# A change to a kernel

A Trainium2 kernel in raw Bass. Each change is traced through the code before it is run; then its result is given, and at the end why.

## The inputs

From the reference program:

~~~python
kernel_name = 'mk_xattn_ffn_d1_seqx_r8_4cdfe2'
~~~

The reference program's inputs, by name, type and shape:

~~~text
x: float32 [8, 128, 128]
ctx_1024: float32 [8, 128, 128]
L0_xattn_igate_w: float32 [8, 384]
L0_xattn_igate_b: float32 [8]
L0_xattn_fgate_w: float32 [8, 384]
L0_xattn_fgate_b: float32 [8]
L0_xattn_ln_scale: float32 [128]
L0_ffn_expert_tokens: float32 [8, 128]
L0_ffn_W1: float32 [8, 128, 512]
L0_ffn_b1: float32 [8, 512]
L0_ffn_W2: float32 [8, 512, 512]
L0_ffn_b2: float32 [8, 512]
L0_ffn_W3: float32 [8, 512, 128]
L0_ffn_b3: float32 [8, 128]
~~~

## The kernel

This version passes the check below. Parts that the changes do not touch are left out, as marked.

~~~python
from collections import namedtuple
from contextlib import ExitStack
import numpy as np
import concourse.bass as bass
from concourse import mybir
F32 = mybir.dt.float32
F32R = mybir.dt.float32r
BF16 = mybir.dt.bfloat16
F16 = mybir.dt.float16
I32 = mybir.dt.int32
U32 = mybir.dt.uint32
ALU = mybir.AluOpType
ACT = mybir.ActivationFunctionType
AX = mybir.AxisListType
B, S, D = 8, 128, 128
NH = 8
DH = D // NH
BH = B * NH
NE = 8
HID = 512
MC = HID // 128
# ... lines 22 to 24 left out
EPS_LN = 1e-5
NEG = -1e38
MAIN = 320
CHUNKS = 9
GAP = 3 * 128 - MAIN
# ... lines 30 to 37 stand in the diff
ROUNDED = {1: (1, 3), 2: (0, 1, 2)}
LAYER = {1: slice(0, HID), 2: slice(HID, HID + MC * HID), 3: slice(HID + MC * HID, HID + MC * HID + MC * D)}
WCOLS = HID + MC * HID + MC * D
def build(nc, x, ctx, igw, igb, fgw, fgb, lns, et, W1, b1, W2, b2, W3, b3, out):
    es = ExitStack()
    with es:
        def sb(name, shape, dt=F32):
            return es.enter_context(nc.sbuf_tensor(name, shape, dt))
# ... lines 46 to 51 left out
        identf = sb("identf", [128, 128])
# ... lines 53 to 56 left out
        places = sb("places", [128, MAIN])
        iotab = sb("iotab", [128, 128], F16)
        hmask = sb("hmask", [128, NH])
        hpick = sb("hpick", [128, NH // 2])
        minus_half = sb("minus_half", [128, NH])
        tokval = sb("tokval", [128, B])
        padval = sb("padval", [128, NC // 3, 3])
        ebase = sb("ebase", [128, NE])
        zrow = sb("zrow", [128, D])
        ones64 = sb("ones64", [BH, S])
        onecol = sb("onecol", [128, 1])
# ... lines 68 to 77 stand in the diff
        ohk = sb("ohk", [128, B, 2, NE])
        maskb = sb("maskb", [128, B, NE], BF16)
        top = sb("top", [128, B, 8])
        topi = sb("topi", [128, B, 8], U32)
        rank_sb = sb("rank_sb", [128, B // 2, NE])
# ... lines 83 to 100 left out
        def at(name, shape, dt=F32):
            return attn.enter_context(nc.sbuf_tensor(name, shape, dt))
        xs = at("xs", [128, B, D])
        cs_in = at("cs_in", [128, B, D])
        qn = at("qn", [128, B, D])
        qT = at("qT", [128, B, S])
# ... lines 107 to 110 left out
        ve1 = at("ve1", [128, B])
        rs1 = at("rs1", [128, B])
# ... lines 113 to 130 left out
        fgt = gt("fgt", [BH, S])
        nabs = gt("nabs", [BH, S])
        expn = gt("expn", [BH, S])
# ... lines 134 to 139 left out
        hn = qT[:, 0:4, :].rearrange("p (a i) d -> p a i d", i=2)
        hl = qT[:, 4:8, :].rearrange("p (a i) d -> p a i d", i=2)
        mark = ExitStack()
        wq = mark.enter_context(nc.sbuf_tensor("wq", [128, B * (BH * 2 + NH)], F32))
# ... lines 144 to 164 stand in the diff
        xg = sb("xg", [128, 2, 3, D])
        xhi = sb("xhi", [128, MAIN], F32R)
        xlo = sb("xlo", [128, MAIN], F32R)
        g1 = sb("g1", [128, MC, MAIN])
        g1h = sb("g1h", [128, MC, MAIN], F32R)
        g1l = sb("g1l", [128, MC, MAIN], F32R)
        g2 = sb("g2", [128, MC, MAIN])
        g2h = sb("g2h", [128, MC, MAIN], F32R)
        g2l = sb("g2l", [128, MC, MAIN], F32R)
        yT = sb("yT", [128, MAIN])
        ys = sb("ys", [128, 2, 3, D])
# ... lines 176 to 188 stand in the diff
        r_turn r_whi r_wlo r_ids r_bias r_gathered r_xT r_xhi r_xlo r_l1 r_gelu1 r_g1h r_g1l
        r_l2 r_gelu2 r_g2h r_g2l r_l3 r_yT r_y r_ys r_added
# ... lines 191 to 210 left out
            return bank[(2 * b + half) % 3]
        arg_bank = bank[3:5]
# ... lines 213 to 224 stand in the diff
        def chosen(x, b):
            if b < B - 2:
                return qm_flat[:, MAIN * (6 * x + b):MAIN * (6 * x + b + 1)]
            return dec_flat[:, MAIN * (2 * x + b - 6):MAIN * (2 * x + b - 5)]
# ... lines 229 to 233 left out
        def _(sp):
# ... lines 235 to 238 left out
            for i in range(2):
                sp.dma_start(cs_in[:, i * half:(i + 1) * half, :],
                             ctx[i * half:(i + 1) * half].rearrange("b s d -> s b d")).then_inc(ctx_in[i], 16)
            for lo, rows, src in ((0, NE * MC, b1.rearrange("e (m p) -> (e m) p", p=128)),
# ... lines 243 to 249 stand in the diff
                    sp.wait_ge(s.rh_zero, 4)
                    for q in range(3):
                        sp.wait_ge(s.part_done, q + 1)
                        sp.dma_start(RH[3 * NH + q:3 * NH + q + 1, :, :], parts[BH:128, q, :]).then_inc(s.max_in, 16)
                    sp.wait_ge(s.lt_ones, 1)
                    for b in range(1, B):
                        sp.dma_start(LT[0:3 * NH, b, :], parts[NH * b:NH * b + NH, :, :]).then_inc(s.lt1_in if b == 1 else s.lt_in, 16)
                    sp.wait_ge(s.max_in, 16 * 3)
                    sp.wait_ge(s.lt_in, 16 * (B - 2))
                sp.dma_start(wraw[:, e, 0:HID], W1[e]).then_inc(w_in[e], 16)
                sp.dma_start(wraw[:, e, HID:HID + MC * HID].rearrange("p (k n) -> p k n", k=MC),
# ... lines 261 to 274 stand in the diff
            sp.wait_ge(s.added, 48 * NE)
        @block.gpsimd
        def _(pool):
            g = nc.gpsimd
            g.memset(onesb[:], 1.0).then_inc(s.ones_done, 1)
# ... lines 280 to 327 left out
            for i in range(2):
                pool.wait_ge(ctx_in[i], 16)
                g.tensor_copy(v1[:, 4 * i:4 * i + 4, :, 0:DH],
# ... lines 331 to 337 stand in the diff
                   allow_small_or_imprecise_dtypes=True).then_inc(s.iota_done, 1)
            g.iota(iotab[:], pattern=[[1, 128]], base=0, channel_multiplier=0,
                   allow_small_or_imprecise_dtypes=True).then_inc(s.iota_done, 1)
            g.iota(tokval[:], pattern=[[S, B]], base=-2 * T, channel_multiplier=1,
                   allow_small_or_imprecise_dtypes=True).then_inc(s.iota_done, 1)
            g.iota(padval[:], pattern=[[0, NC // 3], [128, 3]], base=-T, channel_multiplier=1,
# ... lines 344 to 363 stand in the diff
                    g.tensor_scalar(ohb[:, 2 * b + n, :], iotab[:], rf[:, b, n:n + 1], None, ALU.is_equal)\
                        .then_inc(s.onehots_pool, 1)
                    g.tensor_scalar(oha[:, 2 * b + n, :], iotab[:, 0:NC], cf[:, b, n:n + 1], tokval[:, b:b + 1],
                                    ALU.is_equal, ALU.mult).then_inc(s.onehots_pool, 1)
            def place_tokens(step):
# ... lines 369 to 381 left out
                else:
# ... lines 383 to 394 left out
                    pool.wait_ge(s.listing_pool, 9)
                    g.tensor_scalar(cf[:, 0:4, :], slf[:, 0:4, :], ROUND, -ROUND, ALU.add, ALU.add)\
                        .then_inc(s.listing_pool, 1)
                    pool.wait_ge(s.listing_pool, 10)
                    g.tensor_scalar(minus_row[:], cf[:, 0:4, :], -128.0, None, ALU.mult).then_inc(s.listing_pool, 1)
# ... lines 400 to 416 stand in the diff
                if e >= 4:
                    pool.wait_ge(s.xT_ps, e - 1)
                for c in range(3):
                    n = min(128, MAIN - 128 * c)
# ... lines 421 to 476 left out
        def _(act):
# ... lines 478 to 495 left out
            for src, ready, dst, done in ((bank[6], s.cT_ps, cT, s.cT_done), (bank[7], s.cT_ps, cT, s.cT_done),
                                          (bank[3], s.qT_ps, qT, s.qT_done), (bank[4], s.qT_ps, qT, s.qT_done)):
                i = 0 if src is bank[6] or src is bank[3] else 1
                act.wait_ge(ready, 4 * i + 4)
                a.activation(dst[:, 4 * i:4 * i + 4, :], src[:].rearrange("p (b t) -> p b t", t=S), ACT.Copy).then_inc(done, 1)
            act.wait_ge(s.hpick_done, 1)
# ... lines 502 to 510 stand in the diff
            act.wait_ge(s.mld_done, 1)
            a.activation(em[:], mld[:], ACT.Exp, scale=-1.0).then_inc(s.em_done, 1)
# ... lines 513 to 519 left out
            def weights_hi(e, layer, pieces=range(MC)):
# ... lines 521 to 524 left out
                done = (s.whi1_done, s.whi2_done, s.whi3_done)[layer - 1]
# ... lines 526 to 528 left out
            def decay(b):
                if b >= 2:
                    act.wait_ge(s.pv_ps, b - 1)
                for half in range(2):
# ... lines 533 to 547 stand in the diff
                act.wait_ge(s.selv_done, b // 2 + 1)
                a.activation(chosen(0, b), places[:], ACT.Abs, bias=selv[:, 0, b:b + 1], scale=-1.0).then_inc(s.sel_abs, 1)
                act.wait_ge(s.sel_abs, b + 1)
                a.activation(chosen(0, b), chosen(0, b), ACT.Relu, bias=1.0, scale=-1.0).then_inc(s.sel0_act, 1)
            NP = B // 2
            weights_hi(0, 1)
# ... lines 554 to 569 stand in the diff
                    select_heads(3)
                elif j == 1:
# ... lines 572 to 588 stand in the diff
                    (s.l1_ps, s.gelu1_done, s.g1l_done, s.g1h_act, g1, g1h, 0),
                    (s.l2_ps, s.gelu2_done, s.g2l_done, s.g2h_act, g2, g2h, 32))[layer - 1]
                for m in ms:
                    bias = smt[:, col + MC * e + m:col + MC * e + m + 1]
# ... lines 593 to 652 left out
            with act.If(most > MAIN):
                with act.Fori(0, NE) as e:
# ... lines 655 to 657 left out
                    for c in range(STEPS):
                        for psd, done, dst, col in ((s.r_l1, s.r_gelu1, g1, 0), (s.r_l2, s.r_gelu2, g2, MC)):
                            act.wait_ge(psd, STEPS * e + c + 1)
                            for m in range(MC):
                                a.activation(dst[:, m, 0:REST], bank[m][:, 0:REST], ACT.Gelu,
                                             bias=rbias[:, col + m:col + m + 1]).then_inc(done, 1)
        @block.vector
        def _(dve):
            v = nc.vector
            for i in range(2):
# ... lines 668 to 673 left out
                dve.wait_ge(s.mv1_done, 4 * i + 4)
                v.tensor_scalar_add(ve1[:, 4 * i:4 * i + 4], mv1[:, 4 * i:4 * i + 4, 1], EPS_LN).then_inc(s.ve1_done, 1)
            for b in range(B):
                if b % 4 == 0:
# ... lines 678 to 683 stand in the diff
                v.tensor_scalar(qm[:, h, 4:8, :], bank[4][:].rearrange("p (b t) -> p b t", t=S), hpick[:, h:h + 1], None,
                                ALU.mult).then_inc(s.qm_dve, 1)
# ... lines 686 to 698 stand in the diff
            dve.wait_ge(s.const_zero, 6)
            v.tensor_tensor_scan(lsum[:], ones64[:], logf[:], 0.0, ALU.mult, ALU.add).then_inc(s.scan_done, 1)
            dve.wait_ge(s.scan_done, 1)
            v.scalar_tensor_tensor(out=um[0:BH, :], in0=pv_bank[0][0:BH, 0:S], scalar=gbias[0:BH, :], in1=lsum[:],
# ... lines 703 to 711 left out
            v.tensor_tensor(um1[:], um[:], parts[:, 0, :], ALU.subtract).then_inc(s.um_done, 1)
            dve.wait_ge(s.um_done, 2)
# ... lines 714 to 724 stand in the diff
            dve.wait_ge(s.emTe_done, 1)
# ... lines 726 to 740 left out
            def normalise(j):
# ... lines 742 to 758 left out
                dve.wait_ge(s.hn_done, j + 1)
                for i in range(2):
                    v.bn_stats(st2[:, p, i, :], hn[:, p, i, :]).then_inc(s.st2_done, 1)
                for i in range(2):
# ... lines 763 to 769 stand in the diff
            def rows_wanted(r):
                if r == 1:
                    rk = rank_sb[:, 2:4, :]
                    dve.wait_ge(s.rank_kept, 1)
                else:
                    rk = rank_cols(r).rearrange("p (i e) -> p i e", e=NE)
                    dve.wait_ge(s.rank_ps, r + 1)
                v.scalar_tensor_tensor(out=selv[:, :, 2 * r:2 * r + 2].rearrange("p x b -> p b x"), in0=rk[:, :, 0:2], scalar=1.0,
                                       in1=maskb[:, 2 * r:2 * r + 2, 0:2], op0=ALU.add, op1=ALU.mult).then_inc(s.selv_done, 1)
            def choose_rows(x, b):
                dve.wait_ge(s.selv_done, b // 2 + 1)
                v.tensor_scalar(chosen(x, b), places[:], selv[:, x, b:b + 1], None, ALU.is_equal).then_inc(s.sel_dve, 1)
            def place_tokens():
                quad = slice(4, 8)
                rk = rank_cols(2, 2).rearrange("p (i e) -> p i e", e=NE)
                dve.wait_ge(s.rank_ps, NP)
                v.tensor_scalar(beyond[:, 1], rk, float(MAIN), float(GAP), ALU.is_ge, ALU.mult).then_inc(s.listing_done, 1)
                dve.wait_ge(s.listing_done, 1)
                v.tensor_tensor(beyond[:, 1], beyond[:, 1], rk, ALU.add).then_inc(s.listing_done, 1)
                dve.wait_ge(s.listing_done, 2)
                v.tensor_tensor(place[:, 1], beyond[:, 1], ebase[:].unsqueeze(1).to_broadcast([128, 4, NE]), ALU.add)\
                    .then_inc(s.listing_done, 1)
                dve.wait_ge(s.listing_done, 3)
                v.tensor_tensor(placed[:, 1], ohk[:, quad, :, :], place[:, 1].unsqueeze(2).to_broadcast([128, 4, 2, NE]),
                                ALU.mult).then_inc(s.listing_done, 1)
                dve.wait_ge(s.listing_done, 4)
                v.tensor_reduce(sl[:, quad, :], placed[:, 1], axis=AX.X, op=ALU.add).then_inc(s.listing_done, 1)
                dve.wait_ge(s.listing_done, 5)
                v.tensor_scalar(slf[:, quad, :], sl[:, quad, :], 1.0 / 128, -63.5 / 128, ALU.mult, ALU.add)\
                    .then_inc(s.listing_done, 1)
                dve.wait_ge(s.listing_done, 6)
                v.tensor_scalar(cf[:, quad, :], slf[:, quad, :], ROUND, -ROUND, ALU.add, ALU.add)\
                    .then_inc(s.listing_done, 1)
                dve.wait_ge(s.listing_done, 7)
                v.scalar_tensor_tensor(out=rf[:, quad, :], in0=cf[:, quad, :], scalar=-128.0, in1=sl[:, quad, :],
                                       op0=ALU.mult, op1=ALU.add).then_inc(s.rf_done, 1)
            def onehots(b):
                dve.wait_ge(s.rf_done, 1)
                for n in range(2):
                    v.tensor_scalar(ohb[:, 2 * b + n, :], iotab[:], rf[:, b, n:n + 1], None, ALU.is_equal)\
# ... lines 810 to 866 stand in the diff
                if j >= 1:
                    normalise(j - 1)
                weigh(2 * j + 1)
                if j == 0:
# ... lines 871 to 890 stand in the diff
                    .then_inc(s.cnt_done, 1)
                dve.wait_ge(s.cnt_done, 1)
                v.tensor_reduce(cntf[:], cnt8[:], axis=AX.X, op=ALU.max).then_inc(s.cnt_done, 1)
# ... lines 894 to 928 left out
            def rows_y(e):
                if e >= 2:
                    dve.wait_ge(s.added, 48 * (e - 1))
                if e == NE - 1:
                    for c in range(3):
                        dve.wait_ge(s.y_ps, e + 1 + c)
                        v.tensor_copy(ys[:, e % 2, c, :], y_bank(e, c)[:, 128 * c:128 * c + D]).then_inc(s.ys_done, 1)
                    return
# ... lines 937 to 944 stand in the diff
                onehots(b)
# ... lines 946 to 1002 left out
        def _(pe):
            t = nc.tensor
            def keep_warm(n, scratch=bank[2]):
                for _ in range(n):
                    t.matmul(scratch[:], onesb[:], onesb[:].unsqueeze(1).to_broadcast([128, 4, 128]), start=True, stop=True)
# ... lines 1008 to 1032 left out
            for b in range(B):
                if b % 4 == 0:
# ... lines 1035 to 1046 stand in the diff
                    pe.wait_ge(s.qm_dve, 4)
                for half in range(2):
                    if 2 * b + half >= 3:
                        pe.wait_ge(s.cw_done, 2 * b + half - 2)
                    rows = slice(64 * half, 64 * half + 64)
                    t.matmul(qk_bank(b, half)[:].rearrange("p (h t) -> p h t", t=S), cT[rows, b, :], qm[rows, :, b, :],
                             start=True, stop=True).then_inc(s.qk_ps, 1)
            def exponents(b):
# ... lines 1055 to 1064 left out
                for half in range(2):
                    if b >= 1:
                        pe.wait_ge(s.dec_done, 2 * b + half - 1)
                    dst = arg_bank[half][:].rearrange("p (h t) -> p h t", t=S)
                    t.matmul(dst, LT[:, b, :], RH[:, NH * b + 4 * half:NH * b + 4 * half + 4, :], start=True, stop=False)
                    t.matmul(dst, identb[:], negb[:].unsqueeze(1).to_broadcast([128, 4, S]), start=False, stop=True)\
                        .then_inc(s.arg_ps, 1)
            def values(b):
                if b % 2 == 0 and b >= 4:
                    pe.wait_ge(s.hn_done, b // 2 - 1)
                if b % 4 == 0:
                    pe.wait_ge(s.v1_done, b // 4 + 2)
                for h in range(NH):
                    pe.wait_ge(s.cw_done, 2 * b + h // 4 + 1)
                    c = (DH + 1) * (NH * (b % 2) + h)
# ... lines 1080 to 1102 stand in the diff
                    pe.wait_ge(s.const_done, 7)
                if j == 2:
                    pe.wait_ge(s.dec_done, 2 * B)
# ... lines 1106 to 1118 stand in the diff
                pe.wait_ge(s.rank_kept, 1)
# ... lines 1120 to 1134 stand in the diff
            def lists(b):
                if b == 0:
# ... lines 1137 to 1141 left out
                for n in range(2 * b, 2 * b + 2):
                    last = t.matmul(lists_bank[:, 0:NC], ohb[:, n, :], oha[:, n, :],
                                    start=(n == 0), stop=(n == 2 * B - 1))
                if b == B - 1:
                    last.then_inc(s.lists_ps, 1)
            NP = B // 2
# ... lines 1148 to 1189 stand in the diff
                for c in range(3):
                    n = min(128, MAIN - 128 * c)
                    last = t.transpose(bank[5][:, 128 * c:128 * c + n], xg[0:n, e % 2, c, :], identf[0:n, 0:n])
                last.then_inc(s.xT_ps, 1)
            def product(dst, e, layer, m, ks, ahi, alo, ready=None, k0=0):
                p = e % 2
                n = 3 * k0
                for k in range(k0, ks):
                    if ready is not None:
                        ready(k)
                    for w, act_ in ((whi, ahi), (wlo, ahi), (whi, alo)):
                        last = t.matmul(dst, wcol(w, p, layer, k, m), act_(k), start=(n == 0), stop=(n == 3 * (1 if layer == 1 else MC) - 1))
# ... lines 1202 to 1210 left out
            def layer2(e):
                def ready(k):
# ... lines 1213 to 1313 left out
~~~

## The check

Each version is built for the chip and then run in the instruction-level simulator with its race detector on. The run must end, and the outputs must be finite and agree with the reference within bounds. A version can fail by a data race, a semaphore race, a deadlock, NaN or inf, wrong values, a read of memory that it has not written, or a refusal by the build. The simulator fills memory that was never written with NaN and refuses most reads of bytes that still belong to an earlier tile.

## Change 1, to the kernel above

~~~diff
--- before.py
+++ after.py
@@ -30,8 +30,9 @@
 PLACES = CHUNKS * 128
 RC = 2
 REST = RC * 128
-WARM = {"inputs": 8, "context": 6, "gate weights": 2, "gate scans": 8, "gate rows": 14}
+WARM = {"inputs": 8, "context": 6, "gate weights": 2, "gate rows": 14}
 PAD = 3 * 128
+LN_ORDER = ((0, 0), (1, 0), (0, 1), (1, 1), (0, 2), (1, 2), (0, 3), (1, 3))
 ROUND = 1.5 * 2.0 ** 23
 NC = NE * CHUNKS
 STEPS = (CHUNKS - 3) // RC
@@ -68,10 +69,14 @@
         gw = sb("gw", [48, 128])
         gwt = sb("gwt", [128, 48])
         sm = sb("sm", [72, 128])
-        ets = sb("ets", [NE, D])
-        etsum = sb("etsum", [NE, 1])
+        ets = sb("ets", [NE, 2, D])
+        etsum = sb("etsum", [NE, 2])
+        ett = sb("ett", [128, 2, NE])
+        sx = sb("sx", [128, B, NE])
+        std1 = sb("std1", [128, B])
+        epscol = sb("epscol", [128, 1])
         selv = sb("selv", [128, 2, B])
-        smt = sb("smt", [128, 80])
+        smt = sb("smt", [128, 72])
         gbias = sb("gbias", [128, 1])
         lnsb = sb("lnsb", [128, D])
         b3h = sb("b3h", [128, NE])
@@ -144,21 +149,20 @@
         mark.close()
         st2 = at("st2", [128, 2, 2, 6])
         mv2 = at("mv2", [128, B, 2])
-        ve2 = at("ve2", [128, B])
+        ln2 = at("ln2", [128, B])
         rs2 = at("rs2", [128, B])
         x2 = cs_in
         st3 = at("st3", [128, 2, 2, 6])
         mv3 = at("mv3", [128, B, 2])
-        ve3 = at("ve3", [128, B])
+        ln3 = at("ln3", [128, B])
         rs3 = at("rs3", [128, B])
-        nb3 = at("nb3", [128, B])
         xn = qn
-        x2T = at("x2T", [128, 2, S])
+        hT = at("hT", [128, 2, S])
         qm_flat = qm[:].rearrange("p h b t -> p (h b t)")
         dec_flat = dec[:].rearrange("p i h t -> p (i h t)")
         wc = dec_flat[:, 0:B * (BH * 2 + NH)]
         ohb = at("ohb", [128, 2 * B, 128], F16)
-        oha = at("oha", [128, 2 * B, NC], F16)
+        oha = dec_flat[:, 4 * MAIN:4 * MAIN + B * NC].bitcast(F16).rearrange("p (n c) -> p n c", c=NC)
         attn.close()
         whi.append(sb("whi1", [128, WCOLS], F32R))
         wlo.append(sb("wlo1", [128, WCOLS], F32R))
@@ -176,13 +180,13 @@
         bank = [es.enter_context(nc.psum_tensor(f"bank{i}", [128, 512], F32)) for i in range(8)]
         names = """
         gw_in gw_T gwt_done x_in0 x_in1 ctx_in0 ctx_in1 small_in bias_in w_in0 w_in1 w_in2 w_in3 w_in4 w_in5 w_in6 w_in7
-        ones_done const_zero const_done iota_done ve1_done rs1_done st1_done mv1_done qn_done sm_T smt_done b3h_done et_sum et_done
+        ones_done const_zero const_done iota_done ve1_done rs1_done st1_done mv1_done qn_done sm_T smt_done b3h_done et_done ett_ps ett_done sx_ps sx_done
         qT_ps cT_ps qT_done cT_done wq_zero wpad_done v1_done gates_ps
-        fgt_done nabs_done expn_done softplus_done logf_done scan_done mld_done um_done em_done
+        nabs_done softplus_done logf_done scan_done mld_done um_done em_done
         part_done emT_ps max_in lt0_in lt1_in lt_in emT_done emTe_done delta_done rh_done lt_ones
         hpick_done rh_zero qm_act qm_dve qk_ps arg_ps dec_done cw_done pv_ps den_done hn_done st2_done mv2_done
-        ve2_done rs2_done hl_done x2_done st3_done mv3_done ve3_done rs3_done nb3_done xn_done xnT_ps xnT_done score_ps
-        top_done topi_done oh_done mask_done rank_ps selv_done sel_abs sel0_act sel1_pool sel_dve rank_kept listing_pool listing_done
+        ln_done rs2_done hl_done x2_done st3_done mv3_done rs3_done xn_done xn_last hT_ps hT_done score_ps sum_done
+        top_done topi_done mask_done rank_ps selv_done sel_abs sel0_act sel_pool sel_dve rank_kept listing_pool listing_done
         rf_done onehots_pool onehots_dve lists_ps padterm_done ids_done cnt_done cnti_done
         xn_out x2_out gathered0 gathered1 whi1_done whi2_done whi3_done wlo1_done wlo2_done wlo3_done xT_ps xhi_done xlo_done l1_ps gelu1_done g1h_done
         g1l_done g1h_act g2h_act l2_ps gelu2_done g2h_done g2l_done l3_ps yT_done y_ps ys_done added
@@ -213,12 +217,10 @@
         pv_bank = bank[5:7]
         misc = bank[7]
         lists_bank = bank[5]
-        def xnT_bank(j):
-            return misc if j < B // 2 - 2 else bank[1]
+        def score_bank(j):
+            return misc if j < B // 2 - 2 else bank[1 if j == B // 2 - 2 else 0]
         def y_bank(e, c):
             return bank[6] if e < NE - 1 else bank[c]
-        def score_bank(j):
-            return misc if j < B // 2 - 2 else bank[2 if j == B // 2 - 2 else 0]
         def rank_cols(j, n=1):
             home = misc if j < 2 else bank[4]
             return home[:, 288 + 2 * NE * (j % 2):288 + 2 * NE * (j % 2 + n)]
@@ -243,7 +245,7 @@
                                   (32, NE * MC, b2.rearrange("e (m p) -> (e m) p", p=128)),
                                   (64, NE, b3)):
                 sp.dma_start(sm[lo:lo + rows, :], src).then_inc(s.small_in, 16)
-            sp.dma_start(ets[:], et).then_inc(s.small_in, 16)
+            sp.dma_start(ets[:, 0, :], et).then_inc(s.small_in, 16)
             sp.wait_ge(s.small_in, 16 * 4)
             for e in range(NE):
                 if e == 2:
@@ -261,14 +263,17 @@
                              W2[e].rearrange("(k p) n -> p k n", p=128)).then_inc(w_in[e], 16)
                 sp.dma_start(wraw[:, e, HID + MC * HID:].rearrange("p (k n) -> p k n", k=MC),
                              W3[e].rearrange("(k p) n -> p k n", p=128)).then_inc(w_in[e], 16)
-            sp.wait_ge(s.const_zero, 11)
+            sp.wait_ge(s.const_zero, 12)
             zeros = zrow[:].unsqueeze(1).to_broadcast([128, PAD // 128, D])
             sp.dma_start(xnd[T:T + PAD, :].rearrange("(c p) d -> p c d", p=128), zeros).then_inc(s.xn_out, 16)
             sp.dma_start(out[T:T + PAD, :].rearrange("(c p) d -> p c d", p=128), zeros).then_inc(s.x2_out, 16)
             for b in range(B):
                 sp.wait_ge(s.x2_done, b + 1)
                 sp.dma_start(out[b * S:(b + 1) * S, :], x2[:, b, :]).then_inc(s.x2_out, 16)
-                sp.wait_ge(s.xn_done, b + 1)
+                if b < B - 2:
+                    sp.wait_ge(s.xn_done, b + 1)
+                else:
+                    sp.wait_ge(s.xn_last, b - B + 3)
                 sp.dma_start(xnd[b * S:(b + 1) * S, :], xn[:, b, :]).then_inc(s.xn_out, 16)
             sp.wait_ge(s.x2_out, 16 * (B + 1))
             sp.wait_ge(s.xn_out, 16 * (B + 1))
@@ -331,7 +336,8 @@
                               cs_in[:, 4 * i:4 * i + 4, :].rearrange("p b (h c) -> p b h c", c=DH)).then_inc(s.v1_done, 1)
             g.memset(trib[:], 1.0).then_inc(s.const_zero, 1)
             g.memset(zrow[:], 0.0).then_inc(s.const_zero, 1)
-            pool.wait_ge(s.const_zero, 11)
+            g.memset(epscol[:], EPS_LN).then_inc(s.const_zero, 1)
+            pool.wait_ge(s.const_zero, 12)
             g.affine_select(out=trib[:], in_=trib[:], compare_op=ALU.is_gt, fill=0.0, base=0,
                             pattern=[[1, 128]], channel_multiplier=-1).then_inc(s.const_done, 1)
             g.iota(places[:], pattern=[[1, MAIN]], base=1, channel_multiplier=0,
@@ -344,20 +350,16 @@
                    allow_small_or_imprecise_dtypes=True).then_inc(s.iota_done, 1)
             g.iota(ebase[:], pattern=[[PLACES, NE]], base=0, channel_multiplier=0,
                    allow_small_or_imprecise_dtypes=True).then_inc(s.iota_done, 1)
-            def rsqrt(dst, src, wait, done, j):
-                pool.wait_ge(wait, j + 1)
-                g.tensor_tensor(dst[:, 2 * j:2 * j + 2], src[:, 2 * j:2 * j + 2], minus_half[:, 0:2], ALU.pow)\
-                    .then_inc(done, 1)
-            def negative_mean(j):
+            def norm2(j):
                 pool.wait_ge(s.rs3_done, j + 1)
                 for b in (2 * j, 2 * j + 1):
-                    g.tensor_scalar(nb3[:, b:b + 1], mv3[:, b, 0:1], rs3[:, b:b + 1], -1.0, ALU.mult, ALU.mult)\
-                        .then_inc(s.nb3_done, 1)
-            def choose_rows(b):
+                    g.tensor_scalar(xn[:, b, :], x2[:, b, :], mv3[:, b, 0:1], rs3[:, b:b + 1], ALU.subtract, ALU.mult)\
+                        .then_inc(s.xn_done, 1)
+            def choose_rows(x, b):
                 if b == 0:
                     pool.wait_ge(s.qk_ps, 2 * B)
                 pool.wait_ge(s.selv_done, b // 2 + 1)
-                g.tensor_scalar(chosen(1, b), places[:], selv[:, 1, b:b + 1], None, ALU.is_equal).then_inc(s.sel1_pool, 1)
+                g.tensor_scalar(chosen(x, b), places[:], selv[:, x, b:b + 1], None, ALU.is_equal).then_inc(s.sel_pool, 1)
             def onehots(b):
                 pool.wait_ge(s.listing_pool, 12)
                 for n in range(2):
@@ -400,17 +402,16 @@
                     pool.wait_ge(s.listing_pool, 11)
                     g.tensor_tensor(rf[:, 0:4, :], minus_row[:], sl[:, 0:4, :], ALU.add).then_inc(s.listing_pool, 1)
             NP = B // 2
-            for j in range(NP):
-                rsqrt(rs2, ve2, s.ve2_done, s.rs2_done, j)
-                if j == NP - 2:
-                    choose_rows(0)
-                    choose_rows(1)
-                if j == NP - 1:
-                    place_tokens(1)
-                rsqrt(rs3, ve3, s.ve3_done, s.rs3_done, j)
-                negative_mean(j)
-                if j == NP - 2:
-                    place_tokens(0)
+            norm2(0)
+            norm2(1)
+            choose_rows(1, 0)
+            choose_rows(1, 1)
+            choose_rows(1, 2)
+            choose_rows(1, 3)
+            norm2(2)
+            choose_rows(0, 5)
+            place_tokens(0)
+            place_tokens(1)
             for b in range(4):
                 onehots(b)
             def gather(e):
@@ -502,9 +503,11 @@
             for h in range(NH // 2):
                 a.activation(qm[:, h, 0:4, :], bank[3][:].rearrange("p (b t) -> p b t", t=S), ACT.Copy,
                              scale=hpick[:, h:h + 1]).then_inc(s.qm_act, 1)
-            act.wait_ge(s.nabs_done, 1)
-            a.activation(expn[:], nabs[:], ACT.Exp).then_inc(s.expn_done, 1)
-            act.wait_ge(s.expn_done, 1)
+            act.wait_ge(s.ett_ps, 2)
+            a.activation(ett[:].rearrange("p n e -> p (n e)"), misc[:, 200:216], ACT.Copy).then_inc(s.ett_done, 1)
+            act.wait_ge(s.nabs_done, 2)
+            a.activation(expn[:], nabs[:], ACT.Exp).then_inc(s.softplus_done, 1)
+            act.wait_ge(s.softplus_done, 1)
             a.activation(nabs[:], expn[:], ACT.Ln, bias=onecol[0:BH, :]).then_inc(s.softplus_done, 1)
             act.wait_ge(s.delta_done, 1)
             select_heads(0)
@@ -533,15 +536,17 @@
                     act.wait_ge(s.arg_ps, 2 * b + half + 1)
                     a.activation(dec[:, b % 2, half * 4:half * 4 + 4, :],
                                  arg_bank[half][:].rearrange("p (h t) -> p h t", t=S), ACT.Exp).then_inc(s.dec_done, 1)
-            def keep_x2T(j):
-                act.wait_ge(s.xnT_ps, j + 1)
-                a.activation(x2T[:], xnT_bank(j)[:, 0:2 * S].rearrange("p (i t) -> p i t", t=S), ACT.Copy)\
-                    .then_inc(s.xnT_done, 1)
-            def norm2(j):
-                act.wait_ge(s.nb3_done, 2 * j + 2)
-                for b in (2 * j, 2 * j + 1):
-                    a.activation(xn[:, b, :], x2[:, b, :], ACT.Identity, bias=nb3[:, b:b + 1], scale=rs3[:, b:b + 1])\
-                        .then_inc(s.xn_done, 1)
+            def keep_hT(j):
+                act.wait_ge(s.hT_ps, j + 1)
+                a.activation(hT[:], score_bank(j)[:, 0:2 * S].rearrange("p (i t) -> p i t", t=S), ACT.Copy)\
+                    .then_inc(s.hT_done, 1)
+            def rsqrt(n, j, ready):
+                act.wait_ge(ready, 2 * j + 2)
+                pair = slice(2 * j, 2 * j + 2)
+                mv, ln, rs, done = ((mv2, ln2, rs2, s.rs2_done), (mv3, ln3, rs3, s.rs3_done))[n]
+                a.activation(ln[:, pair], mv[:, pair, 1], ACT.Ln, bias=epscol[:]).then_inc(s.ln_done, 1)
+                act.wait_ge(s.ln_done, LN_ORDER.index((n, j)) + 1)
+                a.activation(rs[:, pair], ln[:, pair], ACT.Exp, scale=-0.5).then_inc(done, 1)
             def choose_rows(b):
                 if b == 0:
                     act.wait_ge(s.qk_ps, 2 * B)
@@ -554,16 +559,22 @@
             weights_hi(0, 2, [0])
             for j in range(NP):
                 decay(2 * j)
-                if j >= 2:
-                    keep_x2T(j - 2)
-                if j == NP - 1:
-                    choose_rows(0)
                 if j == 0:
                     weights_hi(0, 2, [1, 2, 3])
+                    act.wait_ge(s.const_zero, 12)
                 elif j == 1:
                     select_heads(4)
                 elif j == 2:
                     select_heads(6)
+                if j >= 2:
+                    rsqrt(1, j - 2, s.mv3_done)
+                if j == NP - 1:
+                    act.wait_ge(s.rank_ps, 2)
+                    a.activation(rank_sb[:].rearrange("p b e -> p (b e)"), rank_cols(0, 2), ACT.Copy).then_inc(s.rank_kept, 1)
+                if j >= 1:
+                    rsqrt(0, j - 1, s.mv2_done)
+                if j == NP - 1:
+                    choose_rows(0)
                 decay(2 * j + 1)
                 if j == 0:
                     weights_hi(0, 3)
@@ -572,17 +583,16 @@
                     select_heads(5)
                 elif j == 2:
                     select_heads(7)
-                if j >= 2:
-                    norm2(j - 2)
+                if j >= 1:
+                    keep_hT(j - 1)
             choose_rows(1)
-            act.wait_ge(s.rank_ps, 2)
-            a.activation(rank_sb[:].rearrange("p b e -> p (b e)"), rank_cols(0, 2), ACT.Copy).then_inc(s.rank_kept, 1)
-            keep_x2T(NP - 2)
-            norm2(NP - 2)
+            rsqrt(1, NP - 2, s.mv3_done)
             choose_rows(2)
-            keep_x2T(NP - 1)
+            keep_hT(NP - 1)
+            rsqrt(0, NP - 1, s.mv2_done)
             choose_rows(3)
-            norm2(NP - 1)
+            choose_rows(4)
+            rsqrt(1, NP - 1, s.mv3_done)
             a.preload_act_table(ACT.Gelu)
             def gelu(e, layer, ms=range(MC)):
                 psd, done, split, high, dst, dsth, col = (
@@ -678,6 +688,14 @@
                     dve.wait_ge(s.rs1_done, b // 4 + 1)
                 v.tensor_scalar(qn[:, b, :], xs[:, b, :], mv1[:, b, 0:1], rs1[:, b:b + 1], ALU.subtract, ALU.mult)\
                     .then_inc(s.qn_done, 1)
+            dve.wait_ge(s.small_in, 16 * 4)
+            dve.wait_ge(s.bias_in, 48)
+            v.tensor_tensor(ets[:, 1, :], ets[:, 0, :], lnsb[0:NE, :], ALU.mult).then_inc(s.et_done, 1)
+            dve.wait_ge(s.et_done, 1)
+            v.tensor_reduce(etsum[:], ets[:], axis=AX.X, op=ALU.add).then_inc(s.et_done, 1)
+            dve.wait_ge(s.et_done, 2)
+            v.scalar_tensor_tensor(out=ets[:], in0=etsum[:].unsqueeze(2).to_broadcast([NE, 2, D]), scalar=-1.0 / D, in1=ets[:],
+                                   op0=ALU.mult, op1=ALU.add).then_inc(s.et_done, 1)
             dve.wait_ge(s.hpick_done, 1)
             dve.wait_ge(s.qT_done, 2)
             def masked_queries(h):
@@ -686,13 +704,12 @@
             for h in range(NH // 2 - 1):
                 masked_queries(h)
             dve.wait_ge(s.gates_ps, 1)
-            dve.wait_ge(s.bias_in, 48)
-            v.tensor_scalar(fgt[:], pv_bank[0][BH:128, 0:S], gbias[BH:128, :], None, ALU.add).then_inc(s.fgt_done, 1)
-            dve.wait_ge(s.fgt_done, 1)
+            v.tensor_scalar(fgt[:], pv_bank[0][BH:128, 0:S], gbias[BH:128, :], None, ALU.add).then_inc(s.nabs_done, 1)
+            dve.wait_ge(s.nabs_done, 1)
             v.scalar_tensor_tensor(out=nabs[:], in0=fgt[:], scalar=-1.0, in1=fgt[:], op0=ALU.mult, op1=ALU.min)\
                 .then_inc(s.nabs_done, 1)
             masked_queries(NH // 2 - 1)
-            dve.wait_ge(s.softplus_done, 1)
+            dve.wait_ge(s.softplus_done, 2)
             v.scalar_tensor_tensor(out=logf[:], in0=fgt[:], scalar=0.0, in1=nabs[:], op0=ALU.min, op1=ALU.subtract)\
                 .then_inc(s.logf_done, 1)
             dve.wait_ge(s.logf_done, 1)
@@ -714,11 +731,11 @@
             v.tensor_copy(parts[:, 1, :], um1[:]).then_inc(s.part_done, 1)
             dve.wait_ge(s.part_done, 2)
             v.tensor_tensor(parts[:, 2, :], um1[:], parts[:, 1, :], ALU.subtract).then_inc(s.part_done, 1)
-            dve.wait_ge(s.small_in, 16 * 4)
-            v.tensor_reduce(etsum[:], ets[:], axis=AX.X, op=ALU.add).then_inc(s.et_sum, 1)
-            dve.wait_ge(s.et_sum, 1)
-            v.scalar_tensor_tensor(out=ets[:], in0=etsum[:].to_broadcast([NE, D]), scalar=-1.0 / D, in1=ets[:],
-                                   op0=ALU.mult, op1=ALU.add).then_inc(s.et_done, 1)
+            v.tensor_tensor(std1[:], ve1[:], rs1[:], ALU.mult).then_inc(s.sx_done, 1)
+            dve.wait_ge(s.sx_done, 1)
+            dve.wait_ge(s.sx_ps, 1)
+            v.tensor_tensor(sx[:], misc[:, 384:384 + B * NE].rearrange("p (b e) -> p b e", e=NE),
+                            std1[:].unsqueeze(2).to_broadcast([128, B, NE]), ALU.mult).then_inc(s.sx_done, 1)
             dve.wait_ge(s.emT_done, 1)
             v.tensor_scalar_add(emTe[:], emT[:], EPS_NORMALIZER).then_inc(s.emTe_done, 1)
             dve.wait_ge(s.iota_done, 5)
@@ -763,7 +780,6 @@
                     dve.wait_ge(s.st2_done, 2 * j + i + 1)
                     v.bn_aggr(mv2[:, 2 * j + i, :], st2[:, p, i, :]).then_inc(s.mv2_done, 1)
                 dve.wait_ge(s.mv2_done, 2 * j + 2)
-                v.tensor_scalar_add(ve2[:, 2 * j:2 * j + 2], mv2[:, 2 * j:2 * j + 2, 1], EPS_LN).then_inc(s.ve2_done, 1)
                 for i in range(2):
                     v.scalar_tensor_tensor(out=hl[:, p, i, :], in0=hn[:, p, i, :], scalar=mv2[:, 2 * j + i, 0:1],
                                            in1=lnsb[:], op0=ALU.subtract, op1=ALU.mult).then_inc(s.hl_done, 1)
@@ -810,57 +826,53 @@
                         .then_inc(s.onehots_dve, 1)
                     v.tensor_scalar(oha[:, 2 * b + n, :], iotab[:, 0:NC], cf[:, b, n:n + 1], tokval[:, b:b + 1],
                                     ALU.is_equal, ALU.mult).then_inc(s.onehots_dve, 1)
-            def residual_and_choose(j, c):
-                res = 0 <= j < NP
-                choose = 0 <= c < NP
+            def residual_and_choose(j):
                 p = j % 2
-                if res:
-                    dve.wait_ge(s.rs2_done, j + 1)
-                    dve.wait_ge(s.hl_done, 2 * j + 2)
-                    for i in range(2):
-                        b = 2 * j + i
-                        v.scalar_tensor_tensor(out=x2[:, b, :], in0=hl[:, p, i, :], scalar=rs2[:, b:b + 1],
-                                               in1=xs[:, b, :], op0=ALU.mult, op1=ALU.add).then_inc(s.x2_done, 1)
-                if choose:
-                    pair = slice(2 * c, 2 * c + 2)
-                    dve.wait_ge(s.score_ps, c + 1)
-                    for i in range(2):
-                        v.max(top[:, 2 * c + i, :], score_bank(c)[:, 256 + 8 * i:264 + 8 * i]).then_inc(s.top_done, 1)
-                if res:
-                    for i in range(2):
-                        dve.wait_ge(s.x2_done, 2 * j + i + 1)
-                        v.bn_stats(st3[:, p, i, :], x2[:, 2 * j + i, :]).then_inc(s.st3_done, 1)
-                if choose:
-                    for i in range(2):
-                        dve.wait_ge(s.top_done, 2 * c + i + 1)
-                        v.max_index(topi[:, 2 * c + i, :], top[:, 2 * c + i, :], score_bank(c)[:, 256 + 8 * i:264 + 8 * i])\
-                            .then_inc(s.topi_done, 1)
-                if res:
-                    for i in range(2):
-                        dve.wait_ge(s.st3_done, 2 * j + i + 1)
-                        v.bn_aggr(mv3[:, 2 * j + i, :], st3[:, p, i, :]).then_inc(s.mv3_done, 1)
-                if choose:
-                    dve.wait_ge(s.topi_done, 2 * c + 2)
-                    v.tensor_tensor(ohk[:, pair, :, :], iotab[:, 0:NE].unsqueeze(1).unsqueeze(1).to_broadcast([128, 2, 2, NE]),
-                                    topi[:, pair, 0:2].unsqueeze(3).to_broadcast([128, 2, 2, NE]),
-                                    ALU.is_equal).then_inc(s.oh_done, 1)
-                if res:
-                    dve.wait_ge(s.mv3_done, 2 * j + 2)
-                    v.tensor_scalar_add(ve3[:, 2 * j:2 * j + 2], mv3[:, 2 * j:2 * j + 2, 1], EPS_LN).then_inc(s.ve3_done, 1)
-                if choose:
-                    dve.wait_ge(s.oh_done, c + 1)
-                    v.tensor_tensor(maskb[:, pair, :], ohk[:, pair, 0, :], ohk[:, pair, 1, :], ALU.add)\
-                        .then_inc(s.mask_done, 1)
+                pair = slice(2 * j, 2 * j + 2)
+                dve.wait_ge(s.rs2_done, j + 1)
+                dve.wait_ge(s.hl_done, 2 * j + 2)
+                for b in (2 * j, 2 * j + 1):
+                    v.scalar_tensor_tensor(out=x2[:, b, :], in0=hl[:, p, b % 2, :], scalar=rs2[:, b:b + 1],
+                                           in1=xs[:, b, :], op0=ALU.mult, op1=ALU.add).then_inc(s.x2_done, 1)
+                dve.wait_ge(s.score_ps, j + 1)
+                for b in (2 * j, 2 * j + 1):
+                    v.scalar_tensor_tensor(out=sx[:, b, :], in0=score_bank(j)[:, 256 + 8 * (b % 2):264 + 8 * (b % 2)],
+                                           scalar=rs2[:, b:b + 1], in1=sx[:, b, :], op0=ALU.mult, op1=ALU.add)\
+                        .then_inc(s.sum_done, 1)
+                for b in (2 * j, 2 * j + 1):
+                    dve.wait_ge(s.sum_done, b + 1)
+                    v.max(top[:, b, :], sx[:, b, :]).then_inc(s.top_done, 1)
+                for b in (2 * j, 2 * j + 1):
+                    dve.wait_ge(s.x2_done, b + 1)
+                    v.bn_stats(st3[:, p, b % 2, :], x2[:, b, :]).then_inc(s.st3_done, 1)
+                for b in (2 * j, 2 * j + 1):
+                    dve.wait_ge(s.top_done, b + 1)
+                    v.max_index(topi[:, b, :], top[:, b, :], sx[:, b, :]).then_inc(s.topi_done, 1)
+                for b in (2 * j, 2 * j + 1):
+                    dve.wait_ge(s.st3_done, b + 1)
+                    v.bn_aggr(mv3[:, b, :], st3[:, p, b % 2, :]).then_inc(s.mv3_done, 1)
+                dve.wait_ge(s.topi_done, 2 * j + 2)
+                v.tensor_tensor(ohk[:, pair, :, :], iotab[:, 0:NE].unsqueeze(1).unsqueeze(1).to_broadcast([128, 2, 2, NE]),
+                                topi[:, pair, 0:2].unsqueeze(3).to_broadcast([128, 2, 2, NE]),
+                                ALU.is_equal).then_inc(s.mask_done, 1)
+                dve.wait_ge(s.mask_done, 2 * j + 1)
+                v.tensor_tensor(maskb[:, pair, :], ohk[:, pair, 0, :], ohk[:, pair, 1, :], ALU.add)\
+                    .then_inc(s.mask_done, 1)
+            def norm2(j):
+                dve.wait_ge(s.rs3_done, j + 1)
+                for b in (2 * j, 2 * j + 1):
+                    v.tensor_scalar(xn[:, b, :], x2[:, b, :], mv3[:, b, 0:1], rs3[:, b:b + 1], ALU.subtract, ALU.mult)\
+                        .then_inc(s.xn_last, 1)
             NP = B // 2
             weights_lo(0, 1)
             weights_lo(0, 2, [0])
             for j in range(NP):
-                if j >= 3:
-                    rows_wanted(j - 3)
                 weigh(2 * j)
+                if j >= 2:
+                    rows_wanted(j - 2)
                 if j == 0:
-                    dve.wait_ge(s.sm_T, 2)
-                    v.tensor_copy(smt[:], misc[:, 128:208]).then_inc(s.smt_done, 1)
+                    dve.wait_ge(s.sm_T, 1)
+                    v.tensor_copy(smt[:], misc[:, 128:200]).then_inc(s.smt_done, 1)
                     dve.wait_ge(s.smt_done, 1)
                     v.tensor_scalar(b3h[:], smt[:, 64:72], 0.5, None, ALU.mult).then_inc(s.b3h_done, 1)
                     weights_lo(0, 2, [1, 2])
@@ -871,20 +883,14 @@
                     weights_lo(0, 2, [3])
                     weights_lo(0, 3)
                 if j >= 1:
-                    residual_and_choose(j - 1, j - 2)
+                    residual_and_choose(j - 1)
             normalise(NP - 1)
-            rows_wanted(NP - 3)
-            residual_and_choose(NP - 1, -1)
-            residual_and_choose(-1, NP - 2)
-            residual_and_choose(-1, NP - 1)
             rows_wanted(NP - 2)
-            choose_rows(0, B - 4)
-            choose_rows(0, B - 3)
+            residual_and_choose(NP - 1)
+            norm2(NP - 1)
             rows_wanted(NP - 1)
             choose_rows(0, B - 2)
             choose_rows(0, B - 1)
-            for b in range(2, 6):
-                choose_rows(1, b)
             def count_tokens():
                 dve.wait_ge(s.rank_ps, NP + 1)
                 v.tensor_reduce(cnt8[:], misc[:, 320:320 + B * NE].rearrange("p (b e) -> p e b", e=NE), axis=AX.X, op=ALU.add)\
@@ -937,8 +943,8 @@
                 dve.wait_ge(s.y_ps, e + 1)
                 v.tensor_copy(ys[:, e % 2, :, :], bank[6][:, 0:384].rearrange("p (c d) -> p c d", d=D)).then_inc(s.ys_done, 1)
             low_x(0)
-            choose_rows(1, B - 2)
-            choose_rows(1, B - 1)
+            for b in range(4, B):
+                choose_rows(1, b)
             place_tokens()
             split_g(0, 1, range(MC))
             for b in range(4, B):
@@ -1035,12 +1041,19 @@
                     pe.wait_ge(s.qT_done, b // 4 + 1)
                 last = gate_logits(wq, qT, b)
             last.then_inc(s.gates_ps, 1)
+            pe.wait_ge(s.et_done, 3)
+            pe.wait_ge(s.cT_done, 2)
+            for n in range(2):
+                t.transpose(misc[:, 200 + NE * n:200 + NE * n + NE], ets[:, n, :], identf[0:NE, 0:NE]).then_inc(s.ett_ps, 1)
+            def scores_x():
+                pe.wait_ge(s.ett_done, 1)
+                for b in range(B):
+                    last = t.matmul(misc[:, 384 + NE * b:384 + NE * b + NE], qT[:, b, :], ett[:, 0, :], start=True, stop=True)
+                last.then_inc(s.sx_ps, 1)
             def small_transposes():
                 pe.wait_ge(s.small_in, 16 * 4)
                 pe.wait_ge(s.emT_done, 1)
                 t.transpose(misc[:, 128:200], sm[:], identf[0:72, 0:72]).then_inc(s.sm_T, 1)
-                pe.wait_ge(s.et_done, 1)
-                t.transpose(misc[:, 200:208], ets[:], identf[0:NE, 0:NE]).then_inc(s.sm_T, 1)
             def logits(b):
                 pe.wait_ge(s.qm_act, 4)
                 if b >= 4:
@@ -1080,23 +1093,22 @@
                     last = t.matmul(pv_bank[b // 2 % 2][:, c:c + DH + 1], cw[:, b % 2, h, :], v1[:, b, h, :],
                                     start=True, stop=True)
                 last.then_inc(s.pv_ps, 1)
-            def x2_transpose(j):
-                pe.wait_ge(s.x2_done, 2 * j + 2)
+            def h_transpose(j):
+                pe.wait_ge(s.hn_done, j + 1)
                 if j == 0:
                     pe.wait_ge(s.smt_done, 1)
-                elif j < NP - 2:
-                    pe.wait_ge(s.selv_done, j)
-                if j == NP - 2:
-                    pe.wait_ge(s.cw_done, 2 * B)
-                if j == NP - 1:
-                    pe.wait_ge(s.xnT_done, j)
+                elif j == 1:
+                    pe.wait_ge(s.sum_done, 2)
+                    pe.wait_ge(s.selv_done, 1)
+                else:
+                    pe.wait_ge(s.cw_done, 2 * B - 2 if j == NP - 2 else 2 * B)
                 for i in range(2):
-                    last = t.transpose(xnT_bank(j)[:, i * S:(i + 1) * S], x2[:, 2 * j + i, :], identf[:])
-                last.then_inc(s.xnT_ps, 1)
+                    last = t.transpose(score_bank(j)[:, i * S:(i + 1) * S], hn[:, j % 2, i, :], identf[:])
+                last.then_inc(s.hT_ps, 1)
             def scores(j):
-                pe.wait_ge(s.xnT_done, j + 1)
+                pe.wait_ge(s.hT_done, j + 1)
                 for i in range(2):
-                    last = t.matmul(score_bank(j)[:, 256 + 8 * i:264 + 8 * i], x2T[:, i, :], smt[:, 72:80], start=True, stop=True)
+                    last = t.matmul(score_bank(j)[:, 256 + 8 * i:264 + 8 * i], hT[:, i, :], ett[:, 1, :], start=True, stop=True)
                 last.then_inc(s.score_ps, 1)
             def ranks(j):
                 if j == 0:
@@ -1106,13 +1118,11 @@
                 if j == 3:
                     pe.wait_ge(s.selv_done, 3)
                 rk = rank_cols(j)
-                if j < 2:
-                    pe.wait_ge(s.topi_done, 2 * j + 2)
-                pe.wait_ge(s.mask_done, max(j, 1))
+                pe.wait_ge(s.mask_done, 2 * max(j, 1))
                 for b in range(2 * j):
                     t.matmul(rk.rearrange("p (i e) -> p i e", e=NE), onesb[:], maskb[:, b, :].unsqueeze(1).to_broadcast([128, 2, NE]),
                              start=(b == 0), stop=False)
-                pe.wait_ge(s.mask_done, j + 1)
+                pe.wait_ge(s.mask_done, 2 * j + 2)
                 t.matmul(rk, trib[:], maskb[:, 2 * j:2 * j + 2, :].rearrange("p b e -> p (b e)"), start=(j == 0), stop=False)
                 t.matmul(rk[:, NE:2 * NE], onesb[:], maskb[:, 2 * j, :], start=False, stop=True).then_inc(s.rank_ps, 1)
             def counts():
@@ -1120,15 +1130,18 @@
                 t.matmul(misc[:, 320:320 + B * NE], onesb[:], maskb[:].rearrange("p b e -> p (b e)"), start=True, stop=True)\
                     .then_inc(s.rank_ps, 1)
             def gather_rows(x, b):
-                if x == 0 and b < 4:
+                if x == 0 and b < 5:
                     pe.wait_ge(s.sel0_act, b + 1)
-                elif x == 1 and b < 2:
-                    pe.wait_ge(s.sel1_pool, b + 1)
+                elif b < 4 or x == 0 and b == 5:
+                    pe.wait_ge(s.sel_pool, b + 1 if x == 1 else 5)
                 else:
-                    pe.wait_ge(s.sel_dve, b - 3 if x == 0 else b + 3)
+                    pe.wait_ge(s.sel_dve, b - 5 if x == 0 else b - 1)
                 if b == 0:
                     pe.wait_ge(s.hn_done, NP - 1 + x)
-                pe.wait_ge(s.xn_done, b + 1)
+                if b < B - 2:
+                    pe.wait_ge(s.xn_done, b + 1)
+                else:
+                    pe.wait_ge(s.xn_last, b - B + 3)
                 last = t.matmul(x_bank(x)[:, 0:MAIN], xn[:, b, :], chosen(x, b), start=(b == 0), stop=(b == B - 1))
                 if b == B - 1:
                     last.then_inc(s.xT_ps, 1)
@@ -1148,42 +1161,38 @@
             for j in range(NP):
                 logits(2 * j)
                 if j == 0:
-                    keep_warm(WARM["gate scans"])
+                    scores_x()
                     pe.wait_ge(s.em_done, 1)
                     t.transpose(misc[:, 0:BH], em[:], identf[0:BH, 0:BH]).then_inc(s.emT_ps, 1)
                     keep_warm(WARM["gate rows"])
                 exponents(2 * j)
                 if j == 0:
                     small_transposes()
-                if j >= 3:
-                    ranks(j - 3)
+                if j >= 2:
+                    ranks(j - 2)
                 if j >= 1:
                     values(2 * j - 1)
-                if j >= 2:
-                    x2_transpose(j - 2)
                 logits(2 * j + 1)
-                if j >= 2:
-                    scores(j - 2)
                 exponents(2 * j + 1)
+                if j >= 1:
+                    h_transpose(j - 1)
                 values(2 * j)
+                if j >= 1:
+                    scores(j - 1)
+            values(B - 1)
             gather_rows(0, 0)
-            values(B - 1)
-            ranks(NP - 3)
-            x2_transpose(NP - 2)
             gather_rows(0, 1)
-            scores(NP - 2)
-            gather_rows(1, 0)
-            gather_rows(1, 1)
-            x2_transpose(NP - 1)
+            ranks(NP - 2)
+            h_transpose(NP - 1)
             gather_rows(0, 2)
             scores(NP - 1)
-            gather_rows(0, 3)
-            ranks(NP - 2)
+            for b in range(4):
+                gather_rows(1, b)
+            for b in range(3, 6):
+                gather_rows(0, b)
             ranks(NP - 1)
-            for b in range(4, B):
-                gather_rows(0, b)
-            gather_rows(1, 2)
-            gather_rows(1, 3)
+            gather_rows(0, 6)
+            gather_rows(0, 7)
             def x_transpose(e):
                 pe.wait_ge(gathered[e % 2], 48 * (e // 2))
                 pe.wait_ge(s.xlo_done, e)
~~~

### Trace

1. The hunks, in order.
 - Constants: WARM loses "gate scans"; LN_ORDER is added.
 - SBUF: ets is [8,2,128]; ett, sx, std1 and epscol are new; smt shrinks to 72 columns; ve2, ve3 and nb3 go; ln2, ln3 and hT come; oha becomes an F16 view of dec_flat.
 - Semaphores: et_done counts 3, mask_done 2 per pair; new are ett_ps, ett_done, sx_ps, sx_done, ln_done, sum_done, xn_last, sel_pool and hT_*.
 - score_bank becomes misc, misc, bank 1, bank 0.
 - SP: the ets load, const_zero 12, and xn_last for the last two rows.
 - Pool: memset epscol, norm2, and row choices.
 - ACT: ett copy, softplus counts, and rsqrt by Ln and Exp.
 - DVE: ets centring, sx, and residual_and_choose on summed scores.
 - PE: ett transposes, scores_x, h_transpose, rank waits, and gather order.

2. ACT's ln_done is shared by eight Ln calls. Loop trips: j=1 runs (0,0); j=2 runs (1,0),(0,1); j=3 runs (1,1),(0,2); the tail runs (1,2),(0,3),(1,3). LN_ORDER lists exactly this, so each `act.wait_ge(s.ln_done, ...)` names its own Ln.

3. Could the loops hang? At j=1, PE reaches `h_transpose(0)`, needing hn_done 1. DVE gives that in normalise(0), after weigh(2), which needs decay(2). `scores(0)` needs keep_hT(0), which ACT runs after decay(3); decay(3) needs exponents(3), issued before h_transpose(0). residual(0) then receives score_ps 1. At j=3, rows_wanted(1) needs rank_kept, which ACT produces after rsqrt(1,1), on mv3_done 4 from residual(1). ranks(1) on PE comes before values(5), and normalise(2) comes after rows_wanted(1). No cycle appears. In the tail, residual(3) needs rs2_done 4, and ACT's choose_rows(2) before it needs selv_done 2 only.

4. Does oha fit dec? It starts at 4*320=1280 and takes 8*72=576 words, ending at 1856 of 2048. chosen rows in dec_flat end at 1280. Is dec dead when Pool writes? norm2(2) precedes onehots and waits rs3_done 3, which rests on mv3_done 6 from residual(2), issued after weigh(7). That closes it for weigh(7); for values(7), which reads cw, choose_rows(0, 5) waits selv_done 3, which DVE raises after normalise(3) and its wait for pv_ps 8.

5. Row choice counts. Pool makes (1,0..3) as 1 to 4 and (0,5) as 5; `b + 1 if x == 1 else 5` matches. DVE makes (0,6),(0,7) as 1,2 and (1,4..7) as 3 to 6; `b - 5` and `b - 1` match. ACT makes x=0, b=0..4. xn_last for b=6,7 waits 1 and 2, also right.

6. Banks for the late scores. bank 1 last holds logits index 13, released by cw_done 14; the wait is 2*B-2=14. bank 0 last holds index 15, released by 16. Both close. hT is single, but keep_hT(j) waits a transpose issued after scores(j-1), and the skill's TensorE page says matmuls complete in program order.

7. The misc bank (bank 7) at the gate stage. `scores_x` writes columns 384:448, incrementing sx_ps. DVE reads them in `v.tensor_tensor(sx[:], misc[:, 384:384 + B * NE]...)`, after waiting sx_ps. The next PE write is `t.transpose(misc[:, 0:BH], em[:], ...)`, after em_done only. em depends on mld, which DVE finishes before um and the three parts; the sx read comes after those. Does anything hold the transpose until the sx read is over? PE's waits there are ett_done and em_done; neither is produced after the read. sx_done is incremented by the read, but the only printed wait on it is DVE's own wait for 1, on std1. So a PE write and a DVE read of bank 7, all quadrants of the first 64 rows at least, are unordered. The Trainium skill's PSUM page says two engines on one bank and quadrant collide even at disjoint columns, and that guarding must go by bank.

8. Is that hidden by another dependence? The following `small_transposes` waits emT_done, but its producer is not printed; in any case the em transpose has already been issued. DVE's wait for emT_done comes after the read, so it orders DVE behind PE in the wrong direction. The sx read itself has no wait on emT_ps. The suspicion stands.

9. The rank bank. ranks(1) writes misc 304:320. The earlier text waited topi_done 4 before its first matmul; the new text waits `2 * max(j, 1)` = 2, which is residual(0) only. The two b=0,1 matmuls can therefore run before residual(1) has read `score_bank(1)`, misc 272 and below: 256:272. Between scores(1) and ranks(1) PE waits cw_done 11 and dec_done 12, both met before the sum reads of residual(1), since weigh(5) precedes it and decay(5) is ACT work. The hidden lines in exponents are not printed, so cannot be relied on. The wait `mask_done` 4 arrives only for the later matmul. This is a second unordered bank access. h_transpose(1), by contrast, waits sum_done 2 and selv_done 1, so it is guarded.

10. The arithmetic of the scores. The x part is qn times std against centred et, exact up to rounding. The h part uses et*ln centred after the product: sum hn*(ln*et - mean(ln*et)) equals sum (hn-m)*ln*et. The needed sum uses ln*(et-mean et), which differs by mean(et_e)*sum((hn-m)*ln). That vanishes if ln is constant, since hn-m sums to zero; otherwise it moves expert scores by expert-dependent amounts and could flip close choices. The values of lns are not printed, so this stays possible.

11. New operands: epscol is written by Pool and covered by const_zero 12, which ACT awaits at j=0. ett reaches ACT through ett_ps 2. nabs_done 2 and softplus_done 2 match their two increments. The ets op repeats etsum along the free axis, a legal read.

12. Weighing: steps 7 and 9 give unordered accesses of one PSUM bank by PE and DVE on every schedule in the dependence sense, though actual overlap in time is likelier in step 7 than in step 9. Wrong routing from step 10 depends on lns and would show only at the comparison. The forecast is a PSUM bank conflict on misc, first between the em transpose and the sx read.

Verdict before the run: it fails with a data race (chance of passing: 30 in 100).

### Result

The version failed with a data race.

~~~text
PsumBankConflict: PSUM bank conflict (core 0): DVE READ(bank7) and the earlier PE WRITE(bank7) both use PSUM bank 7, partitions 0-31, and nothing orders them: the earlier instruction is PE instruction #62 and engine DVE is only synchronized with PE instructions through #61.
Prior Instruction I-2117 :  PE Matmult wait:S[em_done]>=1 out=[dt.float32@bank7_set:[[512, 128], [1, 64]]] in=[dt.float32@identf_set:[[128, 64], [1, 64]], dt.float32@em_set:[[128, 64], [1, 128]]] start_tensor_calc=True stop_tensor_calc=True is_transpose=True tile_size=(64, 128) tile_position=(0, 0)  update:S[emT_ps]++1
Current Instruction I-1210 : DVE TensorTensor wait:S[sx_ps]>=1 out=[dt.float32@sx_set:[[64, 128], [1, 64]]] in=[dt.float32@bank7_set+384:[[512, 128], [1, 64]], dt.float32@std1_set:[[8, 128], [1, 8], [0, 8]]] op=AluOpType.mult  update:S[sx_done]++1
~~~

## Why change 1 failed

Another version passed the same check. Against the failing version:

~~~diff
--- before.py
+++ after.py
@@ -690,12 +690,15 @@
                     .then_inc(s.qn_done, 1)
             dve.wait_ge(s.small_in, 16 * 4)
             dve.wait_ge(s.bias_in, 48)
-            v.tensor_tensor(ets[:, 1, :], ets[:, 0, :], lnsb[0:NE, :], ALU.mult).then_inc(s.et_done, 1)
-            dve.wait_ge(s.et_done, 1)
-            v.tensor_reduce(etsum[:], ets[:], axis=AX.X, op=ALU.add).then_inc(s.et_done, 1)
-            dve.wait_ge(s.et_done, 2)
-            v.scalar_tensor_tensor(out=ets[:], in0=etsum[:].unsqueeze(2).to_broadcast([NE, 2, D]), scalar=-1.0 / D, in1=ets[:],
-                                   op0=ALU.mult, op1=ALU.add).then_inc(s.et_done, 1)
+            for n in range(2):
+                if n == 1:
+                    dve.wait_ge(s.et_done, 2)
+                    v.tensor_tensor(ets[:, 1, :], ets[:, 0, :], lnsb[0:NE, :], ALU.mult).then_inc(s.et_done, 1)
+                    dve.wait_ge(s.et_done, 3)
+                v.tensor_reduce(etsum[:, n:n + 1], ets[:, n, :], axis=AX.X, op=ALU.add).then_inc(s.et_done, 1)
+                dve.wait_ge(s.et_done, 3 * n + 1)
+                v.scalar_tensor_tensor(out=ets[:, n, :], in0=etsum[:, n:n + 1].to_broadcast([NE, D]), scalar=-1.0 / D,
+                                       in1=ets[:, n, :], op0=ALU.mult, op1=ALU.add).then_inc(s.et_done, 1)
             dve.wait_ge(s.hpick_done, 1)
             dve.wait_ge(s.qT_done, 2)
             def masked_queries(h):
@@ -734,7 +737,7 @@
             v.tensor_tensor(std1[:], ve1[:], rs1[:], ALU.mult).then_inc(s.sx_done, 1)
             dve.wait_ge(s.sx_done, 1)
             dve.wait_ge(s.sx_ps, 1)
-            v.tensor_tensor(sx[:], misc[:, 384:384 + B * NE].rearrange("p (b e) -> p b e", e=NE),
+            v.tensor_tensor(sx[:], bank[6][:, 0:B * NE].rearrange("p (b e) -> p b e", e=NE),
                             std1[:].unsqueeze(2).to_broadcast([128, B, NE]), ALU.mult).then_inc(s.sx_done, 1)
             dve.wait_ge(s.emT_done, 1)
             v.tensor_scalar_add(emTe[:], emT[:], EPS_NORMALIZER).then_inc(s.emTe_done, 1)
@@ -1041,14 +1044,14 @@
                     pe.wait_ge(s.qT_done, b // 4 + 1)
                 last = gate_logits(wq, qT, b)
             last.then_inc(s.gates_ps, 1)
-            pe.wait_ge(s.et_done, 3)
+            pe.wait_ge(s.et_done, 5)
             pe.wait_ge(s.cT_done, 2)
             for n in range(2):
                 t.transpose(misc[:, 200 + NE * n:200 + NE * n + NE], ets[:, n, :], identf[0:NE, 0:NE]).then_inc(s.ett_ps, 1)
             def scores_x():
                 pe.wait_ge(s.ett_done, 1)
                 for b in range(B):
-                    last = t.matmul(misc[:, 384 + NE * b:384 + NE * b + NE], qT[:, b, :], ett[:, 0, :], start=True, stop=True)
+                    last = t.matmul(bank[6][:, NE * b:NE * b + NE], qT[:, b, :], ett[:, 0, :], start=True, stop=True)
                 last.then_inc(s.sx_ps, 1)
             def small_transposes():
                 pe.wait_ge(s.small_in, 16 * 4)
@@ -1087,6 +1090,8 @@
                     pe.wait_ge(s.hn_done, b // 2 - 1)
                 if b % 4 == 0:
                     pe.wait_ge(s.v1_done, b // 4 + 2)
+                if b == 2:
+                    pe.wait_ge(s.sx_done, 2)
                 for h in range(NH):
                     pe.wait_ge(s.cw_done, 2 * b + h // 4 + 1)
                     c = (DH + 1) * (NH * (b % 2) + h)
@@ -1118,6 +1123,8 @@
                 if j == 3:
                     pe.wait_ge(s.selv_done, 3)
                 rk = rank_cols(j)
+                if j < 2:
+                    pe.wait_ge(s.sum_done, 2 * j + 2)
                 pe.wait_ge(s.mask_done, 2 * max(j, 1))
                 for b in range(2 * j):
                     t.matmul(rk.rearrange("p (i e) -> p i e", e=NE), onesb[:], maskb[:, b, :].unsqueeze(1).to_broadcast([128, 2, NE]),
~~~

The change puts the x part of the scores in bank 7. `scores_x()` writes `misc[:, 384 + NE * b:...]` and raises `sx_ps`. PE then needs only `em_done` before `t.transpose(misc[:, 0:BH], em[:], ...)` writes columns 0 to 63 of the same bank. DVE reads columns 384 to 447 after `sx_ps` alone.

The message gives the arithmetic: `sx_ps` synchronizes DVE with PE through #61, while the transpose is #62. Nothing makes PE wait for the read, and DVE's wait on `emT_done` comes after it. Disjoint columns do not help: the PSUM page has the bank-and-quadrant rule, and the message applies it to partitions 0-31.

The repair moves write and read to `bank[6]`, off the em transpose's bank. For the next printed PE writer of bank 6, `values(2)`, it adds `pe.wait_ge(s.sx_done, 2)`; `sx_done` is 1 after `std1` and 2 after the read. The reported pair is cured by separate banks, and the new pair on bank 6 by real ordering.

The fault can show on a chip: by the PSUM page, a PE write and a VectorE read of one bank and quadrant at once raise PSUM_COLLISION, with mostly wrong data read. Whether these two overlap in time there is not run.

The trace in hindsight. Step 7 decided it: it named the very pair in the message and the missing wait. Its clause that `mld` finishes "before um" rests on left-out lines; the printed `um[0:BH, :]` operation directly follows the scan. Its "first 64 rows at least" is a loose bound: the message's output spans 128 partitions.

Step 9's second doubt is not reached by the message; it recounts well (wait 2, columns 304:320 against 256:272) and is likely real. The passing version adds `pe.wait_ge(s.sum_done, 2 * j + 2)`, so it does not have it. Step 10's extra term is absent there too, since `ets[:, 0, :]` is centred before the `lnsb` product. Whether it would flip a choice is not run.

To carry over. When a change parks a new matmul result in a PSUM bank that PE soon writes again, find the wait that holds the next PE write to that bank until the reader is done. Judge by bank and quadrant, even for disjoint columns.
